# A change to a kernel

A Trainium2 kernel in raw Bass. Each change is traced through the code before it is run; then its result is given, and at the end why.

## The inputs

From the reference program:

~~~python
kernel_name = 'mk_hybrid_d1_jaxref_r8_d2a28d'
~~~

The reference program's inputs, by name, type and shape:

~~~text
L0_attn_a_x: float32 [32, 256, 128]
L0_attn_a_W_qkv: float32 [384, 128]
L0_attn_a_b_qkv: float32 [384]
L0_attn_a_W_out: float32 [128, 128]
L0_attn_a_b_out: float32 [128]
L0_attn_b_Wq: float32 [128, 128]
L0_attn_b_Wk: float32 [128, 128]
L0_attn_b_Wv: float32 [128, 128]
L0_attn_b_Wp: float32 [128, 128]
L0_attn_b_pos_emb_k: float32 [256, 8]
L0_ffn_gate_w: float32 [32, 128]
L0_ffn_gate_bias: float32 [32]
L0_ffn_w_gate: float32 [32, 64, 128]
L0_ffn_w_up: float32 [32, 64, 128]
L0_ffn_w_down: float32 [32, 128, 64]
L0_ffn_sh_gate: float32 [128, 128]
L0_ffn_sh_up: float32 [128, 128]
L0_ffn_sh_down: float32 [128, 128]
~~~

## The kernel

This version passes the check below. Parts that the changes do not touch are left out, as marked.

~~~python
import concourse.bass as bass
from concourse import mybir
from contextlib import ExitStack
BATCH, T, D = 32, 256, 128
P = 128
HALVES = T // P
H = 16
HD = D // H
TOPK = int(T * 0.3)
NE, NI = 32, 64
EB = NE * NI // P
NBLK = EB + 1
NG, GSZ = 8, NE // 8
# ... lines 14 to 16 left out
J = 16
A = T // J
HG = 8
VW = HD + 1
EPS = 1e-5
SCALE_A = float(D) ** -0.5
SCALE_B = float(HD) ** -0.5
# ... lines 24 to 26 left out
class Own:
    def __init__(self, eng, sem):
        self.eng, self.sem, self.n = eng, sem, 0
    def mark(self, ins):
        ins.then_inc(self.sem, 1)
        self.n += 1
        return self.n
    def need(self, n):
        self.eng.wait_ge(self.sem, n)
    def link(self, ins):
        self.need(self.mark(ins))
    def end(self):
        if self.n == 0:
            return
        self.need(self.n)
        self.eng.sem_clear(self.sem)
        self.n = 0
def build(nc, x, W_qkv, b_qkv, W_out, b_out, Wq, Wk, Wv, Wp, pos, gate_w, gate_bias,
# ... lines 45 to 49 left out
    AX = mybir.AxisListType.X
    ctx = ExitStack()
    with ctx:
        def sb(name, shape, dt=f32):
            return ctx.enter_context(nc.sbuf_tensor(name, shape, dt))
        def sem(name):
            return ctx.enter_context(nc.semaphore(name))
        bank = [ctx.enter_context(nc.psum_tensor(f"bank{i}", [P, 512], f32)) for i in range(8)]
        misc = bank[6:8]
        xres = sb("xres", [P, BATCH * HALVES, D])
        ident = sb("ident", [P, P])
# ... lines 61 to 67 left out
        wqT = sb("wqT", [P, D])
        wqT_a = sb("wqT_a", [P, D])
        wkT_a = sb("wkT_a", [P, D])
        wkT = sb("wkT", [P, D])
        wvbT = sb("wvbT", [P, D])
        wpT = sb("wpT", [P, D])
        px = sb("px", [P, T + (A - 1) * J])
        mask_h16 = sb("mask_h16", [P, H])
# ... lines 76 to 83 left out
        half_pow = sb("half_pow", [P, HALVES])
        eps_t = sb("eps_t", [P, HALVES])
        stats = sb("stats", [P, HALVES, 6])
        mv = sb("mv", [P, HALVES, 2])
        vareps = sb("vareps", [P, HALVES])
        rstd = sb("rstd", [P, HALVES])
        xn = sb("xn", [P, HALVES, D])
        xT = sb("xT", [P, T])
        mx = sb("mx", [P, HALVES, 8])
        mlast = sb("mlast", [P, HALVES, 8])
        nb = sb("nb", [P, 2, HALVES])
        work = sb("work", [P, HALVES, T])
        prob = sb("prob", [P, 2, HALVES, T])
        pT = sb("pT", [P, 2, HALVES, T])
        rinv = sb("rinv", [P, HALVES * H])
        onrm = sb("onrm", [P, HALVES, D])
        oT = sb("oT", [P, T])
        sctx = ctx.enter_context(ExitStack())
        def sb_setup(name, shape):
            return sctx.enter_context(nc.sbuf_tensor(name, shape, f32))
# ... lines 104 to 229 left out
        def norm_dve(dve, own, b, s):
            rows = xres[:, bass.ds(b * HALVES, HALVES), :]
# ... lines 232 to 242 left out
        def norm_pool(pool, own, b, s):
            pool.wait_ge(s["mv"], b + 1)
            own.link(pool.tensor_tensor(vareps[:, :], mv[:, :, 1], eps_t[:, :], ALU.add))
            pool.tensor_tensor(rstd[:, :], vareps[:, :], half_pow[:, :], ALU.pow).then_inc(s["rstd"], 1)
            own.end()
        def sems(tag, names):
            return {n: sem(f"{tag}_{n}") for n in names.split()}
# ... lines 250 to 257 left out
        def ab(name, shape, dt=f32):
            return actx.enter_context(nc.sbuf_tensor(name, shape, dt))
# ... lines 260 to 302 left out
        S = bank[0:3]
        PT = bank[3:5]
        O = bank[5]
        o_all = O[:, 0:HALVES * H * VW].rearrange("p (n w) -> p n w", w=VW)
        def runs(t, lag=0, n=GROUPS):
            return not isinstance(t, int) or 0 <= t - lag < n
        def wait(eng, sm, v):
            if not (isinstance(v, int) and v <= 0):
                eng.wait_ge(sm, v)
        M0, M1 = misc
        USES = ({"v": 0, "xT": -1, "oT": 2, "q0": -1, "q1": -1, "k0": -1, "k1": -1, "qn": -1},
                {"f0": 1, "n0": 2, "y": 2, "f1": 1, "n1": 1, "ktok": -1, "qtok": -1, "gram": -1, "mom": -1})
        def before(m, b, what):
            order = USES[m]
            first = sum(lag == -1 for lag in order.values())
# ... lines 318 to 326 left out
        def signs(t, what, tiles=GT):
# ... lines 328 to 351 left out
        with nc.Block() as block:
# ... lines 353 to 369 left out
                    pool.tensor_tensor(rstd[:, :], vareps[:, :], half_pow[:, :], ALU.pow).then_inc(s["rstd"], 1)
# ... lines 371 to 393 left out
            def _(pe):
# ... lines 395 to 400 left out
                def turn_x(b, n):
                    pe.wait_ge(s["xn"], b + 1)
                    use0(n)
                    for h in range(HALVES):
                        last = nc.tensor.transpose(M0[:, h * P:(h + 1) * P], xn[:, h, :], ident[:, :])
                    last.then_inc(s["m0"], 1)
                def project(m, n):
                    use0(n)
                    for j in range(2):
                        last = nc.tensor.matmul(M0[:, j * T:(j + 1) * T], wqkT[:, m // 2, 2 * (m % 2) + j, :],
                                                (xT if m < 2 else xTc)[:, :], start=True, stop=True)
                    last.then_inc(s["m0"], 1)
                def values(n):
                    use0(n)
                    for h in range(HALVES):
                        nc.tensor.matmul(M0[:, h * P:(h + 1) * P], xT[:, h * P:(h + 1) * P], wvT[:, :], start=True, stop=False)
                        last = nc.tensor.matmul(M0[:, h * P:(h + 1) * P], ones1[:, :], bv[:, :], start=False, stop=True)
                    last.then_inc(s["m0"], 1)
                def queries(n):
                    use0(n)
                    nc.tensor.matmul(M0[:, 0:T], wqT_a[:, :], xT[:, :], start=True, stop=True).then_inc(s["m0"], 1)
# ... lines 422 to 449 left out
                def scores(t, h, u):
                    g = 8 * (u % 2) + h
                    par = u // 2 % 2
                    wait(pe, s["evac"], GT * t + (-2, 0)[h] if h < 2 else GT * t + 2 * h - 4)
                    r = slice(PAD32 * (g % 4), PAD32 * (g % 4) + HD)
                    for i in range(HALVES):
                        last = nc.tensor.matmul(S[h % 3][:, i * T:(i + 1) * T], q4[r, par, g // 4, i * P:(i + 1) * P],
                                                k4[r, par, g // 4, :], start=True, stop=True)
                    last.then_inc(s["scores"], 1)
                scores(0, 0, 0)
                scores(0, 1, 0)
                def step(t, b, u):
# ... lines 462 to 467 left out
                        nc.tensor.matmul(M1[0:1, 0:GT], ones128[:, :], fail[:, :], start=True, stop=True).then_inc(s["m1"], 1)
                    def turn(h):
                        wait(pe, s["p"], 8 * (t - 2) + h + 1)
                        for i in range(HALVES):
                            for k in range(HALVES):
                                last = nc.tensor.transpose(PT[h % 2][:, k * T + i * P:k * T + (i + 1) * P],
                                                           prob[:, h % 2, i, k * P:(k + 1) * P], ident[:, :])
                        last.then_inc(s["pused"], 1)
                    def weigh(h):
# ... lines 477 to 492 left out
                    def turn_o():
                        pe.wait_ge(s["on"], t - 2)
                        use0(m0_before(bb, "oT"))
                        for i in range(HALVES):
                            last = nc.tensor.transpose(M0[:, i * P:(i + 1) * P], onrm[:, i, :], ident[:, :])
                        last.then_inc(s["m0"], 1)
                    def project_o():
                        wait(pe, s["m0c"], m0_before(bb, "oT") + 1)
                        use1(m1_before(bb, "y"))
                        for i in range(HALVES):
                            nc.tensor.matmul(M1[:, i * P:(i + 1) * P], oT[:, i * P:(i + 1) * P], woT[:, :], start=True, stop=False)
                            last = nc.tensor.matmul(M1[:, i * P:(i + 1) * P], ones1[:, :], bo[:, :], start=False, stop=True)
                        last.then_inc(s["m1"], 1)
# ... lines 506 to 533 left out
                    if even and front:
                        wait(pe, s["m0c"], m0_before(bb, "k1") + 1)
# ... lines 536 to 547 left out
            def _(act):
                own = Own(act, s["aown"])
                act.wait_ge(s["inid"], 32)
                def take_x(n):
                    wait(act, s["m0"], n + 1)
                    own.link(nc.scalar.activation(xT[:, :], M0[:, 0:T], ACT.Copy, accum_out=xsum[:, 0:1]))
                    own.link(nc.scalar.mul(xsum[:, 1:2], xsum[:, 0:1], -1.0 / T))
                    nc.scalar.activation(xTc[:, :], xT[:, :], ACT.Identity, bias=xsum[:, 1:2]).then_inc(s["m0c"], 1)
                def take_q(m, par, n):
                    wait(act, s["m0"], n + 1)
# ... lines 558 to 563 left out
                    last.then_inc(s["m0c"], 1)
                def take_v(slot, n):
                    wait(act, s["m0"], n + 1)
                    nc.scalar.copy(vaug4[:, slot, :, :, 0:HD].rearrange("p t h d -> p (t h) d"),
                                   M0[:, 0:T].rearrange("p (n d) -> p n d", d=HD)).then_inc(s["m0c"], 1)
                def take_qn(n):
                    wait(act, s["m0"], n + 1)
                    nc.scalar.activation(qnat[:, :], M0[:, 0:T], ACT.Identity, bias=bnat[:, 0:1]).then_inc(s["m0c"], 1)
# ... lines 572 to 576 left out
                def exponentials(t, h, u):
# ... lines 578 to 582 left out
                    last.then_inc(s["exp"], 1)
                def step(t, b, u):
# ... lines 585 to 594 left out
                    if runs(t, 3):
                        wait(act, s["pv"], 8 * (t - 2))
                        nc.scalar.copy(osum[:, :, :].rearrange("p c i -> p (c i)"), O[:, :]).then_inc(s["oc"], 1)
                    def copy_pt(h):
                        wait(act, s["pused"], 8 * (t - 2) + h + 1)
                        wait(act, s["pv"], 8 * (t - 2) + h - 1)
                        nc.scalar.copy(pT[:, h % 2, :, :].rearrange("p t i -> p (t i)"), PT[h % 2][:, :]).then_inc(s["pt"], 1)
# ... lines 602 to 605 left out
                    for h in range(9):
# ... lines 607 to 624 left out
                        if even and h == 3 and runs(bb, 2, BATCH):
                            wait(act, s["m0"], m0_before(bb, "oT") + 1)
                            nc.scalar.copy(oT[:, :], M0[:, 0:T]).then_inc(s["m0c"], 1)
# ... lines 628 to 636 left out
            def _(dve):
# ... lines 638 to 642 left out
                dve.wait_ge(s["ini"], 3)
                def statistics(b):
                    for h in range(HALVES):
                        n = own.mark(V.bn_stats(stats[:, h, :], xrow(b, h)))
                    own.need(n)
                    for h in range(HALVES):
                        n = V.bn_aggr(mv[:, h, :], stats[:, h, :])
                    n.then_inc(s["mv"], 1)
                def xrow(b, h):
                    if isinstance(b, int):
                        return xres[:, b * HALVES + h, :]
                    return xres[:, bass.ds(b * HALVES + h, 1), :].rearrange("p a d -> p (a d)")
                def normed(b):
                    dve.wait_ge(s["rstd"], b + 1)
                    for h in range(HALVES):
                        n = V.tensor_scalar(xn[:, h, :], xrow(b, h), mv[:, h, 0:1], rstd[:, h:h + 1], ALU.subtract, ALU.mult)
                    n.then_inc(s["xn"], 1)
                def take_k(n):
                    wait(dve, s["m1"], n + 1)
                    V.tensor_copy(ktok[:, :, :].rearrange("p i d -> p (i d)"), M1[:, 0:T]).then_inc(s["m1c"], 1)
                def take_qr(n):
                    wait(dve, s["m1"], n + 1)
                    V.tensor_copy(qtok[:, :, :].rearrange("p i d -> p (i d)"), M1[:, 0:T]).then_inc(s["m1c"], 1)
                def take_g(n):
                    wait(dve, s["m1"], n + 1)
                    V.tensor_tensor(gram[:, :], M1[:, 0:P], mask_bd[:, :, :].rearrange("p h d -> p (h d)"), ALU.mult).then_inc(s["m1c"], 1)
                def take_mom(b, n):
                    wait(dve, s["m1"], n + 1)
                    wait(dve, s["m1c"], n - 1)
                    V.tensor_tensor(prod[:, :, :].rearrange("p n d -> p (n d)"), M1[:, 0:T], qtok[:, :, :].rearrange("p i d -> p (i d)"),
                                    ALU.mult).then_inc(s["m1c"], 1)
                    wait(dve, s["m1c"], n + 1)
                    own.link(V.tensor_reduce(var[:, :], prod[:, :, :], AX, ALU.add))
                    V.tensor_scalar(var[:, :], var[:, :], 0.0, None, ALU.max).then_inc(s["var"], 1)
                def guess(b, par):
# ... lines 678 to 680 left out
                    dve.sem_inc(s["u0"], 2)
# ... lines 682 to 688 left out
                def step(t, b, u):
# ... lines 690 to 695 left out
                    def evac(h):
                        if not runs(t, -1):
                            return
                        wait(dve, s["scores"], 8 * (t + 1) + h + 1)
# ... lines 700 to 706 left out
                    def judge():
                        V.tensor_scalar(fail[:, :], fine[:, z2, :], -1.0, 1.0, ALU.mult, ALU.add).then_inc(s["failed"], 1)
# ... lines 709 to 726 left out
                    def move(k, done, prev, out):
                        if runs(t):
# ... lines 729 to 732 left out
                            V.tensor_tensor(out, prev, tmp[:, :], ALU.add).then_inc(s[done], 1)
                    def normalise():
                        n1 = m1_before(bb, "n0" if even else "n1")
                        wait(dve, s["m1"], n1 + 1)
# ... lines 737 to 739 left out
                        V.tensor_tensor(onrm[:, :, :].rearrange("p i (h d) -> p i h d", d=HD)[:, :, q:q + 8, :], sums[:, :, :, 0:HD],
                                        rinv8[:, :, :].unsqueeze(3).to_broadcast([P, HALVES, 8, HD]), ALU.mult).then_inc(s["m1c"], 1)
                        wait(dve, s["m1c"], n1 + 1)
                        dve.sem_inc(s["on"], 1)
                    def check_flags():
                        n1 = m1_before(bb, "f0" if even else "f1")
                        wait(dve, s["m1"], n1 + 1)
                        V.tensor_copy(flags[:, 0:GT], M1[0:1, 0:GT]).then_inc(s["m1c"], 1)
                        wait(dve, s["m1c"], n1 + 1)
                        own.link(V.tensor_reduce(flags[:, GT:GT + 1], flags[:, 0:GT], AX, ALU.max))
                        redo(dve, V, z2)
                        dve.sem_inc(s["okay"], 1)
                    def probabilities(h):
                        if not runs(t, 2):
                            return
                        wait(dve, s["exp"], 8 * (t - 2) + h + 1)
                        wait(dve, s["pused"], 8 * (t - 2) + h - 1)
# ... lines 757 to 765 left out
                    for h in range(8):
# ... lines 767 to 793 left out
                        if h == 6 and even and tail:
                            wait(dve, s["m1"], m1_before(bb, "y") + 1)
                            for i in range(HALVES):
                                n = V.tensor_tensor(xrow(bb - 2, i), xrow(bb - 2, i), M1[:, i * P:(i + 1) * P], ALU.add)
                            n.then_inc(s["m1c"], 1)
# ... lines 799 to 814 left out
                    if u == 3:
                        dve.sem_inc(s["gate"], 1)
# ... lines 817 to 852 left out
        m1 = sb("m1", [P, HALVES * NG])
# ... lines 854 to 861 left out
        def xrow(b, h):
            if isinstance(b, int):
                return xres[:, b * HALVES + h, :]
            return xres[:, bass.ds(b * HALVES + h, 1), :].rearrange("p a d -> p (a d)")
        def wait(eng, sm, v):
            if not (isinstance(v, int) and v <= 0):
                eng.wait_ge(sm, v)
        def experts(tag):
            s = sems(tag, "mv rstd xn m mc gu th gm hid lg comb yused own pown gate")
# ... lines 871 to 873 left out
            SLOT = {"p1": 0, "p2": 1, "p3": 3, "xT": 4, "p4": 5, "rt": 6, "p5": 7, "p6": 9, "p7": 11, "cT": 15, "p0": 16}
            AHEAD = ("xT", "rt", "cT", "p0")
            def use(b, what):
                order = [w for w in SLOT if not (isinstance(b, int) and b == BATCH - 1 and w in AHEAD)]
                return 4 + len(SLOT) * b + order.index(what)
# ... lines 879 to 891 left out
            with nc.Block() as block:
                @block.gpsimd
                def _(pool):
                    own = Own(pool, s["pown"])
                    def deviation(b):
                        pool.wait_ge(s["mv"], b + 1)
                        own.link(pool.tensor_tensor(vareps[:, :], mv[:, :, 1], eps_t[:, :], ALU.add))
                        pool.tensor_tensor(rstd[:, :], vareps[:, :], half_pow[:, :], ALU.pow).then_inc(s["rstd"], 1)
                    deviation(0)
                    own.end()
                    def batch(b, par, more):
                        for e in range(EB):
                            pool.wait_ge(s["mc"], 4 + len(SLOT) * b if e < 2 else use(b, f"p{e // 2}") + 1)
                            wait(pool, s["lg"], NBLK * b + e - 3 if e >= NBUF else NBLK * b + e - 4)
                            pool.wait_ge(s["gm"], products(b, e) + 1)
                            pool.tensor_tensor(hid[:, e % NBUF, :], g_m[:, e % NBUF, :],
                                               cbs[:, e // 2 % NBUF, e % 2 * T:(e % 2 + 1) * T], ALU.mult).then_inc(s["hid"], 1)
                            if e == 1 and more:
                                deviation(b + 1)
                    all_batches(pool, batch, own.end)
                @block.tensor
                def _(pe):
# ... lines 914 to 918 left out
                    def turn_x(b, n):
                        pe.wait_ge(s["xn"], b + 1)
                        wait(pe, s["mc"], n)
                        for h in range(HALVES):
                            last = nc.tensor.transpose(M[:, h * P:(h + 1) * P], xn[:, h, :], ident[:, :])
                        last.then_inc(s["m"], 1)
# ... lines 925 to 941 left out
                    def down(b, e, par):
                        if e == 0:
                            wait(pe, s["yused"], b - 1)
# ... lines 945 to 959 left out
                    def batch(b, par, more):
# ... lines 961 to 986 left out
                def _(act):
# ... lines 988 to 990 left out
                    def take(b, par, w, n):
# ... lines 992 to 1009 left out
                    def batch(b, par, more):
# ... lines 1011 to 1025 left out
                def _(dve):
# ... lines 1027 to 1029 left out
                    def statistics(b):
                        dve.sem_inc(s["gate"], 1)
                        for h in range(HALVES):
                            n = own.mark(V.bn_stats(stats[:, h, :], xrow(b, h)))
                        own.need(n)
                        for h in range(HALVES):
                            n = V.bn_aggr(mv[:, h, :], stats[:, h, :])
                        n.then_inc(s["mv"], 1)
                    def normed(b):
                        dve.wait_ge(s["rstd"], b + 1)
                        for h in range(HALVES):
                            n = V.tensor_scalar(xn[:, h, :], xrow(b, h), mv[:, h, 0:1], rstd[:, h:h + 1], ALU.subtract, ALU.mult)
                        n.then_inc(s["xn"], 1)
                    def router(b, n_rt):
# ... lines 1044 to 1052 left out
                        return [
# ... lines 1054 to 1061 left out
                            lambda: [V.tensor_tensor(gsc[:, :, 0:NG], m1[:, :].rearrange("p (h g) -> p h g", h=HALVES),
                                                     m2[:, :].rearrange("p (h g) -> p h g", h=HALVES), ALU.add)],
# ... lines 1064 to 1067 left out
                            lambda: [V.tensor_tensor(by_group, by_group, gm[:, :, :].unsqueeze(3).to_broadcast([P, HALVES, NG, GSZ]), ALU.mult)],
                            lambda: [V.tensor_scalar(sc_[:, :, :], sc_[:, :, :], 0.0, None, ALU.add)],
# ... lines 1070 to 1072 left out
                            lambda: [V.tensor_scalar(wsum[:, :], wsum[:, :], 1e-20, None, ALU.add)],
                            lambda: [V.reciprocal(wsum[:, :], wsum[:, :])],
                            lambda: [V.tensor_scalar(comb[:, h, :], comb[:, h, :], wsum[:, h:h + 1], 0.5 * ROUTED_SCALE, ALU.mult, ALU.mult) for h in H2],
                            lambda: [V.tensor_copy(pieces[:, :, 0, :], comb[:, :, :])],
                            lambda: [V.tensor_tensor(rest[:, :, :], comb[:, :, :], pieces[:, :, 0, :], ALU.subtract)],
                            lambda: [V.tensor_copy(pieces[:, :, 1, :], rest[:, :, :])],
                            lambda: [V.tensor_tensor(pieces[:, :, 2, :], rest[:, :, :], pieces[:, :, 1, :], ALU.subtract)],
                        ]
                    def run(f):
                        if own.n:
                            own.need(own.n)
                        for i in f():
                            own.mark(i)
                    def done():
                        own.need(own.n)
                        dve.sem_inc(s["comb"], 1)
                    statistics(0)
                    normed(0)
                    for f in router(0, 1):
                        run(f)
                    done()
                    own.end()
                    FIRST, EACH = 8, 4
                    def add_y(b, par):
                        dve.wait_ge(s["lg"], NBLK * (b + 1))
                        for h in range(HALVES):
                            n = V.tensor_tensor(xrow(b, h), xrow(b, h), Y[par][h][:, 0:D], ALU.add)
                        n.then_inc(s["yused"], 1)
                    def batch(b, par, more):
                        steps = router(b + 1, use(b, "rt")) if more else []
                        at = 0
                        for e in range(NBLK):
                            def some(k):
                                nonlocal at
                                if e >= FIRST:
                                    for _ in range(k):
                                        if at < len(steps):
                                            run(steps[at])
                                            at += 1
                            some(1)
                            g = GU[e % 3]
                            dve.wait_ge(s["th"], products(b, e) + 1)
                            wait(dve, s["gm"], products(b, e) - 1)
                            n = own.mark(V.scalar_tensor_tensor(g_s[:, e % 3, :], th[:, e % 3, :], 1.0, g[:, 0:T], ALU.add, ALU.mult))
                            some(1)
                            own.need(n)
                            if e < EB:
                                wait(dve, s["hid"], EB * b + e - 3)
                            else:
                                wait(dve, s["lg"], NBLK * b)
                            V.tensor_tensor(g_m[:, e % NBUF if e < EB else NBUF, :], g_s[:, e % 3, :], g[:, T:2 * T], ALU.mult).then_inc(s["gm"], 1)
                            some(EACH - 2)
                            if more and e == 0:
                                statistics(b + 1)
                            if more and e == 3:
                                normed(b + 1)
                            if at == len(steps) and at:
                                done()
                                steps, at = [], 0
                            if e == 2 and not (isinstance(b, int) and b == 0):
                                add_y(b - 1, 1 - par)
                    all_batches(dve, batch, own.end)
# ... lines 1135 to 1291 stand in the diff
            @block.sync
            def _(sp):
                for c in range(4):
                    n = BATCH * HALVES // 4
                    sp.dma_start(out_dram[:, c * n:(c + 1) * n, :], xres[:, c * n:(c + 1) * n, :]).then_inc(s_out, 16)
                sp.wait_ge(s_out, 16 * 4)
_INS = ['L0_attn_a_x', 'L0_attn_a_W_qkv', 'L0_attn_a_b_qkv', 'L0_attn_a_W_out', 'L0_attn_a_b_out',
        'L0_attn_b_Wq', 'L0_attn_b_Wk', 'L0_attn_b_Wv', 'L0_attn_b_Wp', 'L0_attn_b_pos_emb_k',
        'L0_ffn_gate_w', 'L0_ffn_gate_bias', 'L0_ffn_w_gate', 'L0_ffn_w_up', 'L0_ffn_w_down',
        'L0_ffn_sh_gate', 'L0_ffn_sh_up', 'L0_ffn_sh_down']
def kernel(**inputs):
    import numpy as _np
    import concourse.bacc as _bacc
    from concourse import mybir as _mybir
    from concourse.bass_utils import run_bass_kernel_spmd as _run
    nc = _bacc.Bacc("TRN2", target_bir_lowering=False, num_devices=1)
    arrays, args = {}, []
    for name in _INS:
        a = _np.ascontiguousarray(inputs[name])
        arrays[f"in_{name}_dram"] = a
        args.append(nc.dram_tensor(f"in_{name}_dram", a.shape, _mybir.dt.from_np(a.dtype), kind="ExternalInput").ap())
    args.append(nc.dram_tensor("out_0_dram", (BATCH, T, D), _mybir.dt.float32, kind="ExternalOutput").ap())
    build(nc, *args)
    r = _run(nc, [arrays], core_ids=[0])
    return r.results[0]["out_0_dram"]
~~~

## The check

Each version is built for the chip and then run in the instruction-level simulator with its race detector on. The run must end, and the outputs must be finite and agree with the reference within bounds. A version can fail by a data race, a semaphore race, a deadlock, NaN or inf, wrong values, a read of memory that it has not written, or a refusal by the build. The simulator fills memory that was never written with NaN and refuses most reads of bytes that still belong to an earlier tile. The race detector takes semaphore waits and drains, with what follows from them, as order. Queue order serves between TensorE's matmuls and transposes, except in the row-tile case below; on another engine it does not order a compute instruction's write after an earlier compute instruction's read, whatever the distance. It also counts as data races, when nothing orders them, two engines on one PSUM bank and 32-partition quadrant, reads included; two matmuls from different row tiles of one tiling mode into one bank and quadrant; and two Pool instructions in which different Q7 cores both read or both write the same 16 partitions, the cores being counted from each operand's start partition. A wait on an engine's compute instruction covers its earlier compute instructions. Most reads of SBUF or PSUM bytes last written under another tensor's name are refused, padding included.

## Change 1, to the kernel above

~~~diff
--- before.py
+++ after.py
@@ -1135,157 +1135,281 @@
                     add_y(BATCH - 1, 1)
                     dve.wait_ge(s["yused"], BATCH)
         experts("f1")
-        wqrep = sb("wqrep", [P, H, P])
-        vaug = sb("vaug", [P, HALVES, H, VW])
-        q1 = sb("q1", [P, A, HG, J])
-        q2 = sb("q2", [P, A, H, J])
-        qTb = sb("qTb", [P, T])
-        kTb = sb("kTb", [P, T])
-        pTb = sb("pTb", [P, 2, HALVES, HG, P])
-        mxb = sb("mxb", [P, 2, HALVES])
-        s = sems("b", "mv rstd xn tr cp yused q1 rep q2 scores nmax sdve sact pused pt pv on y own pown gate2 vini")
+        bctx = ctx.enter_context(ExitStack())
+        def bb_(name, shape):
+            return bctx.enter_context(nc.sbuf_tensor(name, shape, f32))
+        wqrep = bb_("wqrep", [P, H, P])
+        vaug = bb_("vaug", [P, 2, HALVES, H, VW])
+        q1 = bb_("q1", [P, 2, A, HG, J])
+        q2 = bb_("q2", [P, A, H, J])
+        xTb = bb_("xTb", [P, T])
+        qTb = bb_("qTb", [P, T])
+        kTb = bb_("kTb", [P, 2, T])
+        pTb = bb_("pTb", [P, 2, HALVES, HG, P])
+        mxb = bb_("mxb", [P, 2, HALVES])
+        s = sems("b", "mv rstd xn m0 m0c m1 m1c q1 scores smax nmax exp pused pt pv on yused ini own pown gate")
         PAIRS = H
+        S = bank[0:2]
+        PT = bank[2:4]
+        O = bank[4]
+        M0, M1 = bank[5], bank[6]
+        o_all = O[:, 0:HALVES * H * VW].rearrange("p (n w) -> p n w", w=VW)
+        SLOT0 = {"xT'": 5, "qk'": 6, "oT": 6, "v'": 7}
+        SLOT1 = {"r5": 0, "r6": 2, "r7": 4, "y": 7, "r0'": 8, "r1'": 9, "r2'": 10, "r3'": 12, "r4'": 14}
+        FIRST0, FIRST1 = 3, 5
+        def use(slots, first, b, what):
+            static = isinstance(b, int)
+            order = [w for w in slots if not (static and (b == 0 and w in ("oT", "y") or b == BATCH - 1 and w[-1] == "'"))]
+            return first + len(slots) * b - (0 if static and b == 0 else 1) + order.index(what)
+        def batches(eng, batch, end):
+            batch(0, 0, False, True)
+            end()
+            with eng.Fori(0, BATCH // 2 - 1) as i:
+                for v in range(2):
+                    batch(i * 2 + (1 + v), (1 + v) % 2, True, True)
+                    end()
+            batch(BATCH - 1, 1, True, False)
+            end()
+        LAST0 = use(SLOT0, FIRST0, BATCH - 1, "oT") + 1
+        LAST1 = use(SLOT1, FIRST1, BATCH - 1, "y") + 1
         with nc.Block() as block:
             @block.gpsimd
             def _(pool):
                 own = Own(pool, s["pown"])
-                with pool.Fori(0, BATCH) as b:
-                    norm_pool(pool, own, b, s)
+                def deviation(b):
+                    pool.wait_ge(s["mv"], b + 1)
+                    own.link(pool.tensor_tensor(vareps[:, :], mv[:, :, 1], eps_t[:, :], ALU.add))
+                    pool.tensor_tensor(rstd[:, :], vareps[:, :], half_pow[:, :], ALU.pow).then_inc(s["rstd"], 1)
+                    own.end()
+                deviation(0)
+                with pool.Fori(0, BATCH - 1) as b:
+                    deviation(b + 1)
             @block.tensor
             def _(pe):
-                pe.sem_inc(s["pv"], 2)
-                pe.sem_inc(s["pused"], 2)
-                with pe.Fori(0, BATCH) as b:
+                def turn_x(b, n):
                     pe.wait_ge(s["xn"], b + 1)
+                    wait(pe, s["m0c"], n)
                     for h in range(HALVES):
-                        last = nc.tensor.transpose(misc[0][:, h * P:(h + 1) * P], xn[:, h, :], ident[:, :])
-                    last.then_inc(s["tr"], 1)
-                    pe.wait_ge(s["yused"], b + 1)
-                    pe.wait_ge(s["cp"], 4 * b + 1)
-                    nc.tensor.matmul(misc[1][:, 0:T], wqT[:, :], xT[:, :], start=True, stop=True)
-                    nc.tensor.matmul(misc[1][:, T:2 * T], wkT[:, :], xT[:, :], start=True, stop=True).then_inc(s["tr"], 1)
+                        last = nc.tensor.transpose(M0[:, h * P:(h + 1) * P], xn[:, h, :], ident[:, :])
+                    last.then_inc(s["m0"], 1)
+                def project(n):
+                    wait(pe, s["m0c"], n)
+                    nc.tensor.matmul(M0[:, 0:T], wqT[:, :], xTb[:, :], start=True, stop=True)
+                    nc.tensor.matmul(M0[:, T:2 * T], wkT[:, :], xTb[:, :], start=True, stop=True).then_inc(s["m0"], 1)
+                def values(n):
+                    wait(pe, s["m0c"], n)
                     for h in range(HALVES):
-                        last = nc.tensor.matmul(misc[0][:, h * P:(h + 1) * P], xT[:, h * P:(h + 1) * P], wvbT[:, :], start=True, stop=True)
-                    last.then_inc(s["tr"], 1)
-                    for r in range(H // 2):
-                        if r >= 2:
-                            pe.wait_ge(s["q2"], H // 2 * b + r - 1)
+                        last = nc.tensor.matmul(M0[:, h * P:(h + 1) * P], xTb[:, h * P:(h + 1) * P], wvbT[:, :], start=True, stop=True)
+                    last.then_inc(s["m0"], 1)
+                def repeat(r, n):
+                    wait(pe, s["m1c"], n)
+                    for i in range(2):
+                        last = nc.tensor.matmul(M1[:, i * T:(i + 1) * T], wqrep[:, 2 * r + i, :], xTb[:, :], start=True, stop=True)
+                    last.then_inc(s["m1"], 1)
+                def scores(b, u, par):
+                    wait(pe, s["exp"], PAIRS * b + u - 1)
+                    hg = u // 8
+                    for i in range(2):
+                        a = 8 * ((u // 4) % 2) + 2 * (u % 4) + i
+                        o = S[u % 2][:, i * T:(i + 1) * T]
+                        r = slice(64 * hg, 64 * hg + 64)
+                        nc.tensor.matmul(o, q1[r, par, a, :, :], kTb[r, par, :], start=True, stop=False)
+                        last = nc.tensor.matmul(o, q2[:, a, hg * HG:(hg + 1) * HG, :], px[:, (A - 1 - a) * J:(A - 1 - a) * J + T],
+                                                start=False, stop=True)
+                    last.then_inc(s["scores"], 1)
+                def turn(b, u):
+                    pe.wait_ge(s["exp"], PAIRS * b + u + 1)
+                    wait(pe, s["pt"], PAIRS * b + u - 1)
+                    for t in range(HALVES):
                         for i in range(2):
-                            last = nc.tensor.matmul(PT[r % 2][:, i * T:(i + 1) * T], wqrep[:, 2 * r + i, :], xT[:, :], start=True, stop=True)
-                        last.then_inc(s["rep"], 1)
-                    pe.wait_ge(s["q2"], H // 2 * b + H // 2)
-                    pe.wait_ge(s["q1"], b + 1)
-                    pe.wait_ge(s["cp"], 4 * b + 3)
-                    def scores(u):
-                        pe.wait_ge(s["sdve"], PAIRS * b + u + 1)
-                        pe.wait_ge(s["sact"], PAIRS * b + u + 1)
-                        hg = u // 8
-                        for i in range(2):
-                            a = 8 * ((u // 4) % 2) + 2 * (u % 4) + i
-                            o = S[u % 3][:, i * T:(i + 1) * T]
-                            r = slice(64 * hg, 64 * hg + 64)
-                            nc.tensor.matmul(o, q1[r, a, :, :], kTb[r, :], start=True, stop=False)
-                            last = nc.tensor.matmul(o, q2[:, a, hg * HG:(hg + 1) * HG, :], px[:, (A - 1 - a) * J:(A - 1 - a) * J + T],
-                                                    start=False, stop=True)
-                        last.then_inc(s["scores"], 1)
-                    def weigh(g):
+                            o = PT[u % 2][:, t * T:(t + 1) * T].rearrange("p (h i j) -> p h i j", h=HG, i=2)[:, :, i, :]
+                            last = nc.tensor.transpose(o, prob[:, u % 2, i, t * P:(t + 1) * P], ident[:, :])
+                    last.then_inc(s["pused"], 1)
+                def weigh(b, par, g, j):
+                    if j == 0:
                         pe.wait_ge(s["pt"], PAIRS * b + 4 * g + 4)
-                        hg, i = g // 2, g % 2
-                        for h in range(HG):
-                            for t in range(HALVES):
-                                o = (i * H + hg * HG + h) * VW
-                                last = nc.tensor.matmul(O[:, o:o + VW], pTb[:, g % 2, t, h, :], vaug[:, t, hg * HG + h, :],
-                                                        start=(t == 0), stop=(t == HALVES - 1))
+                    if g == 0 and j == 0:
+                        wait(pe, s["on"], b)
+                    hg, i = g // 2, g % 2
+                    for h in (2 * j, 2 * j + 1):
+                        for t in range(HALVES):
+                            o = (i * H + hg * HG + h) * VW
+                            last = nc.tensor.matmul(O[:, o:o + VW], pTb[:, g % 2, t, h, :], vaug[:, par, t, hg * HG + h, :],
+                                                    start=(t == 0), stop=(t == HALVES - 1))
+                    if j == 3:
                         last.then_inc(s["pv"], 1)
-                    for u in range(3):
-                        scores(u)
+                def turn_o(b, n):
+                    pe.wait_ge(s["on"], b + 1)
+                    wait(pe, s["m0c"], n)
+                    for i in range(HALVES):
+                        last = nc.tensor.transpose(M0[:, i * P:(i + 1) * P], onrm[:, i, :], ident[:, :])
+                    last.then_inc(s["m0"], 1)
+                def project_o(n0, n1):
+                    pe.wait_ge(s["m0c"], n0)
+                    wait(pe, s["m1c"], n1)
+                    for i in range(HALVES):
+                        last = nc.tensor.matmul(M1[:, i * P:(i + 1) * P], oT[:, i * P:(i + 1) * P], wpT[:, :], start=True, stop=True)
+                    last.then_inc(s["m1"], 1)
+                turn_x(0, 0)
+                project(1)
+                values(2)
+                pe.wait_ge(s["ini"], 2)
+                for r in range(5):
+                    repeat(r, r)
+                pe.wait_ge(s["m1c"], 4)
+                pe.wait_ge(s["q1"], 1)
+                pe.wait_ge(s["m0c"], 3)
+                scores(0, 0, 0)
+                scores(0, 1, 0)
+                def batch(b, par, prev, more):
                     for u in range(PAIRS):
-                        pe.wait_ge(s["sact"], PAIRS * b + u + 4)
-                        if u >= 2:
-                            pe.wait_ge(s["pt"], PAIRS * b + u - 1)
-                        for t in range(HALVES):
-                            for i in range(2):
-                                o = PT[u % 2][:, t * T:(t + 1) * T].rearrange("p (h i j) -> p h i j", h=HG, i=2)[:, :, i, :]
-                                last = nc.tensor.transpose(o,
-                                                           prob[:, u % 2, i, t * P:(t + 1) * P], ident[:, :])
-                        last.then_inc(s["pused"], 1)
-                        if u + 3 < PAIRS:
-                            scores(u + 3)
-                        if u % 4 == 1 and u > 4:
-                            weigh(u // 4 - 1)
-                    weigh(3)
-                    pe.wait_ge(s["on"], b + 1)
-                    for i in range(HALVES):
-                        last = nc.tensor.transpose(misc[0][:, i * P:(i + 1) * P], onrm[:, i, :], ident[:, :])
-                    last.then_inc(s["tr"], 1)
-                    pe.wait_ge(s["cp"], 4 * b + 4)
-                    for i in range(HALVES):
-                        last = nc.tensor.matmul(misc[1][:, i * P:(i + 1) * P], oT[:, i * P:(i + 1) * P], wpT[:, :], start=True, stop=True)
-                    last.then_inc(s["y"], 1)
+                        g, j = (u - 5) // 4, (u - 5) % 4
+                        if u >= 5:
+                            weigh(b, par, g, j)
+                        elif prev:
+                            weigh(b - 1, 1 - par, *((2, 3) if u == 0 else (3, u - 1)))
+                        for w in [w for w, at in SLOT0.items() if at == u]:
+                            if w == "oT" and prev:
+                                turn_o(b - 1, use(SLOT0, FIRST0, b, w))
+                            elif w[-1] == "'" and more:
+                                n = use(SLOT0, FIRST0, b, w)
+                                {"xT'": lambda: turn_x(b + 1, n), "qk'": lambda: project(n), "v'": lambda: values(n)}[w]()
+                        for w in [w for w, at in SLOT1.items() if at == u]:
+                            if w == "y":
+                                if prev:
+                                    project_o(use(SLOT0, FIRST0, b, "oT") + 1, use(SLOT1, FIRST1, b, w))
+                            elif more or w[-1] != "'":
+                                repeat(int(w[1]), use(SLOT1, FIRST1, b, w))
+                        turn(b, u)
+                        if u == PAIRS // 2 - 2:
+                            pe.wait_ge(s["m1c"], use(SLOT1, FIRST1, b, "r7") + 1)
+                        if u == PAIRS - 2 and more:
+                            pe.wait_ge(s["m1c"], use(SLOT1, FIRST1, b, "r3'") + 1)
+                            pe.wait_ge(s["q1"], b + 2)
+                            pe.wait_ge(s["m0c"], use(SLOT0, FIRST0, b, "v'") + 1)
+                        if u + 2 < PAIRS:
+                            scores(b, u + 2, par)
+                        elif more:
+                            scores(b + 1, u + 2 - PAIRS, 1 - par)
+                batches(pe, batch, lambda: None)
+                for g, j in ((2, 3), (3, 0), (3, 1), (3, 2), (3, 3)):
+                    weigh(BATCH - 1, 1, g, j)
+                turn_o(BATCH - 1, LAST0)
+                project_o(LAST0 + 1, LAST1)
             @block.scalar
             def _(act):
-                act.sem_inc(s["sact"], 3)
-                act.wait_ge(s["vini"], 1)
-                with act.Fori(0, BATCH) as b:
-                    act.wait_ge(s["tr"], 4 * b + 1)
-                    nc.scalar.copy(xT[:, :], misc[0][:, 0:T]).then_inc(s["cp"], 1)
-                    act.wait_ge(s["tr"], 4 * b + 2)
-                    nc.scalar.copy(qTb[:, :], misc[1][:, 0:T])
-                    nc.scalar.copy(kTb[:, :], misc[1][:, T:2 * T]).then_inc(s["cp"], 1)
-                    act.wait_ge(s["tr"], 4 * b + 3)
-                    nc.scalar.copy(vaug[:, :, :, 0:HD].rearrange("p t h d -> p (t h) d"),
-                                   misc[0][:, 0:T].rearrange("p (n d) -> p n d", d=HD)).then_inc(s["cp"], 1)
+                def take(par, w, n):
+                    act.wait_ge(s["m0"], n + 1)
+                    if w == "xT'":
+                        i = nc.scalar.copy(xTb[:, :], M0[:, 0:T])
+                    elif w == "qk'":
+                        nc.scalar.copy(kTb[:, par, :], M0[:, T:2 * T])
+                        i = nc.scalar.copy(qTb[:, :], M0[:, 0:T])
+                    elif w == "v'":
+                        i = nc.scalar.copy(vaug[:, par, :, :, 0:HD].rearrange("p t h d -> p (t h) d"),
+                                           M0[:, 0:T].rearrange("p (n d) -> p n d", d=HD))
+                    else:
+                        i = nc.scalar.copy(oT[:, :], M0[:, 0:T])
+                    i.then_inc(s["m0c"], 1)
+                act.wait_ge(s["ini"], 1)
+                take(0, "xT'", 0)
+                take(0, "qk'", 1)
+                take(0, "v'", 2)
+                def batch(b, par, prev, more):
                     for u in range(PAIRS):
                         act.wait_ge(s["nmax"], PAIRS * b + u + 1)
-                        act.wait_ge(s["pused"], PAIRS * b + u + 1)
+                        wait(act, s["pused"], PAIRS * b + u - 1)
                         for i in range(2):
-                            last = nc.scalar.activation(prob[:, u % 2, i, :], S[u % 3][:, i * T:(i + 1) * T], ACT.Exp,
+                            last = nc.scalar.activation(prob[:, u % 2, i, :], S[u % 2][:, i * T:(i + 1) * T], ACT.Exp,
                                                         bias=nb[:, u % 2, i:i + 1], scale=SCALE_B)
-                        last.then_inc(s["sact"], 1)
-                    act.wait_ge(s["tr"], 4 * b + 4)
-                    nc.scalar.copy(oT[:, :], misc[0][:, 0:T]).then_inc(s["cp"], 1)
+                        last.then_inc(s["exp"], 1)
+                        for w in [w for w, at in SLOT0.items() if at == u]:
+                            if prev if w == "oT" else more:
+                                take(1 - par, w, use(SLOT0, FIRST0, b, w))
+                batches(act, batch, lambda: None)
+                take(0, "oT", LAST0)
             @block.vector
             def _(dve):
                 own = Own(dve, s["own"])
                 V = nc.vector
-                V.memset(vaug[:, :, :, :], 1.0).then_inc(s["vini"], 1)
+                V.memset(vaug[:, :, :, :, :], 1.0).then_inc(s["ini"], 1)
                 V.tensor_copy(wqrep[:, :, :].rearrange("p h (j d) -> p h j d", d=HD),
-                              wqT[:, :].rearrange("p (h d) -> p h d", d=HD).unsqueeze(2).to_broadcast([P, H, J, HD])).then_inc(s["yused"], 1)
-                dve.sem_inc(s["sdve"], 3)
-                with dve.Fori(0, BATCH) as b:
-                    norm_dve(dve, own, b, s)
-                    for r in range(H // 2):
-                        dve.wait_ge(s["rep"], H // 2 * b + r + 1)
-                        V.tensor_tensor(q2[:, :, 2 * r:2 * r + 2, :].rearrange("p a h j -> p h a j"),
-                                        PT[r % 2][:, :].rearrange("p (h a j) -> p h a j", h=2, a=A),
-                                        mask_h16[:, :].unsqueeze(1).unsqueeze(1).to_broadcast([P, 2, A, J]), ALU.mult).then_inc(s["q2"], 1)
-                    dve.wait_ge(s["cp"], 4 * b + 2)
-                    V.tensor_tensor(q1[:, :, :, :], qTb[:, :].rearrange("p (a j) -> p a j", j=J).unsqueeze(2).to_broadcast([P, A, HG, J]),
+                              wqT[:, :].rearrange("p (h d) -> p h d", d=HD).unsqueeze(2).to_broadcast([P, H, J, HD])).then_inc(s["ini"], 1)
+                def statistics(b):
+                    dve.sem_inc(s["gate"], 1)
+                    for h in range(HALVES):
+                        n = own.mark(V.bn_stats(stats[:, h, :], xrow(b, h)))
+                    own.need(n)
+                    for h in range(HALVES):
+                        n = V.bn_aggr(mv[:, h, :], stats[:, h, :])
+                    n.then_inc(s["mv"], 1)
+                def normed(b):
+                    dve.wait_ge(s["rstd"], b + 1)
+                    for h in range(HALVES):
+                        n = V.tensor_scalar(xn[:, h, :], xrow(b, h), mv[:, h, 0:1], rstd[:, h:h + 1], ALU.subtract, ALU.mult)
+                    n.then_inc(s["xn"], 1)
+                def mask(r, n):
+                    dve.wait_ge(s["m1"], n + 1)
+                    V.tensor_tensor(q2[:, :, 2 * r:2 * r + 2, :].rearrange("p a h j -> p h a j"),
+                                    M1[:, :].rearrange("p (h a j) -> p h a j", h=2, a=A),
+                                    mask_h16[:, :].unsqueeze(1).unsqueeze(1).to_broadcast([P, 2, A, J]), ALU.mult).then_inc(s["m1c"], 1)
+                def by_head(par, n):
+                    dve.wait_ge(s["m0c"], n + 1)
+                    V.tensor_tensor(q1[:, par, :, :, :], qTb[:, :].rearrange("p (a j) -> p a j", j=J).unsqueeze(2).to_broadcast([P, A, HG, J]),
                                     mask_h8[:, :].unsqueeze(1).unsqueeze(3).to_broadcast([P, A, HG, J]), ALU.mult).then_inc(s["q1"], 1)
-                    def copy_pt(u):
-                        dve.wait_ge(s["pused"], PAIRS * b + u + 3)
-                        if u % 4 == 0:
-                            dve.wait_ge(s["pv"], 4 * b + u // 4 + 1)
-                        V.tensor_copy(pTb[:, (u // 4) % 2, :, :, 2 * J * (u % 4):2 * J * (u % 4 + 1)],
-                                      PT[u % 2][:, :].rearrange("p (t h r) -> p t h r", t=2, h=HG)).then_inc(s["pt"], 1)
-                    for u in range(PAIRS):
-                        dve.wait_ge(s["scores"], PAIRS * b + u + 1)
-                        V.tensor_reduce(mxb[:, u % 2, :], S[u % 3][:, :].rearrange("p (i t) -> p i t", i=2), AX, ALU.max).then_inc(s["sdve"], 1)
-                        dve.wait_ge(s["sdve"], PAIRS * b + u + 4)
-                        V.tensor_scalar(nb[:, u % 2, :], mxb[:, u % 2, :], -SCALE_B, None, ALU.mult).then_inc(s["nmax"], 1)
-                        if u >= 1:
-                            copy_pt(u - 1)
-                    copy_pt(PAIRS - 1)
-                    dve.wait_ge(s["pv"], 4 * b + 6)
+                def copy_pt(b, u, g, v):
+                    dve.wait_ge(s["pused"], PAIRS * b + u + 1)
+                    if v == 0:
+                        wait(dve, s["pv"], 4 * b + g - 1)
+                    V.tensor_copy(pTb[:, g % 2, :, :, 2 * J * v:2 * J * (v + 1)],
+                                  PT[u % 2][:, :].rearrange("p (t h r) -> p t h r", t=2, h=HG)).then_inc(s["pt"], 1)
+                def normalise(b):
+                    dve.wait_ge(s["pv"], 4 * b + 4)
                     own.link(V.reciprocal(rinv[:, :], o_all[:, :, HD]))
                     V.tensor_tensor(onrm[:, :, :].rearrange("p i (h d) -> p (i h) d", d=HD), o_all[:, :, 0:HD],
                                     rinv[:, :].unsqueeze(2).to_broadcast([P, HALVES * H, HD]), ALU.mult).then_inc(s["on"], 1)
-                    dve.wait_ge(s["y"], b + 1)
-                    rows = xres[:, bass.ds(b * HALVES, HALVES), :]
-                    V.tensor_tensor(rows, rows, misc[1][:, 0:T].rearrange("p (i d) -> p i d", i=HALVES), ALU.add).then_inc(s["yused"], 1)
-                    dve.wait_ge(s["yused"], b + 2)
-                    dve.sem_inc(s["gate2"], 1)
-                    own.end()
+                def add_y(b, n):
+                    dve.wait_ge(s["m1"], n + 1)
+                    for h in range(HALVES):
+                        i = V.tensor_tensor(xrow(b, h), xrow(b, h), M1[:, h * P:(h + 1) * P], ALU.add)
+                    i.then_inc(s["m1c"], 1)
+                statistics(0)
+                normed(0)
+                by_head(0, 1)
+                for r in range(5):
+                    mask(r, r)
+                own.end()
+                def batch(b, par, prev, more):
+                    for u in range(PAIRS):
+                        dve.wait_ge(s["scores"], PAIRS * b + u + 1)
+                        V.tensor_reduce(mxb[:, u % 2, :], S[u % 2][:, :].rearrange("p (i t) -> p i t", i=2), AX, ALU.max).then_inc(s["smax"], 1)
+                        dve.wait_ge(s["smax"], PAIRS * b + u + 1)
+                        V.tensor_scalar(nb[:, u % 2, :], mxb[:, u % 2, :], -SCALE_B, None, ALU.mult).then_inc(s["nmax"], 1)
+                        if u >= 1:
+                            copy_pt(b, u - 1, (u - 1) // 4, (u - 1) % 4)
+                        elif prev:
+                            copy_pt(b - 1, PAIRS - 1, 3, 3)
+                        if u == 0 and more:
+                            statistics(b + 1)
+                        if u == 2 and more:
+                            normed(b + 1)
+                        if u == 5 and prev:
+                            normalise(b - 1)
+                        if u == 7 and more:
+                            by_head(1 - par, use(SLOT0, FIRST0, b, "qk'"))
+                        for w in [w for w, at in SLOT1.items() if at == u]:
+                            if w == "y":
+                                if prev:
+                                    add_y(b - 1, use(SLOT1, FIRST1, b, w))
+                            elif more or w[-1] != "'":
+                                mask(int(w[1]), use(SLOT1, FIRST1, b, w))
+                batches(dve, batch, own.end)
+                copy_pt(BATCH - 1, PAIRS - 1, 3, 3)
+                normalise(BATCH - 1)
+                add_y(BATCH - 1, LAST1)
+                dve.wait_ge(s["m1c"], LAST1 + 1)
+                own.end()
+        bctx.close()
         experts("f2")
         s_out = sem("s_out")
         with nc.Block() as block:
~~~

### Trace

1. Hunks in order.
- Buffers: `wqrep`, `vaug`, `q1`, `q2`, `xTb`, `qTb`, `kTb`, `pTb`, `mxb` move to `bctx`. `vaug`, `q1` and `kTb` gain a 2-slot dimension, and `xTb` is new.
- Banks: `S` is 0-1, `PT` 2-3, `O` 4, `M0` 5, `M1` 6.
- Semaphores: a new set of 20 names, plus the `use` numbering and the `batches` driver.
- Pool: `deviation` runs one batch ahead.
- PE, ACT and DVE: batch b carries the tail of b-1 and the front of b+1.
- `bctx.close()` comes before `experts("f2")`.

2. Driver. `batch(0,0,False,True)`, then `i*2+(1+v)` for i 0..14 gives b=1..30 with par 1,0, then b=31 with par 1. Every batch appears once and parity alternates.

3. M0 numbers. Setup uses 0,1,2. For b=0, `oT` is dropped, so xT', qk', v' are 3,4,5. For b=1: 3+4-1=6, so xT' 6, qk' 7, oT 8, v' 9. b=30 gives 122..125; b=31 keeps only oT: 3+124-1=126. `LAST0`=127. PE visits u=5,6,6,7 in dict order, and ACT does the same. The numbers are gapless.

4. M1 numbers. Setup is 0..4. b=0 without y is 5..12. b=1 starts at 5+9-1=13. b=30 starts at 274 and ends at 282. b=31 has r5,r6,r7,y at 283..286. `LAST1`=287, and the final `add_y` waits m1≥288, which `project_o` supplies. Only PE raises m0 and m1, only ACT m0c, only DVE m1c, so no wait has two possible suppliers.

5. Does `q2`, which has one slot, get overwritten while scores still read it? Row r covers heads 2r,2r+1; u 0..7 reads heads 0-7 and u 8..15 reads heads 8-15. r0' at u=8: `mask` follows the DVE wait scores≥16b+9, so scores 7 has finished. r4' at u=14 writes heads 8,9 while scores(b,15) reads them. That scores was issued at the end of PE u=13, before `repeat` r4' at u=14. The PE page says matmuls complete in program order, and `mask` waits m1≥n+1, so it has finished.
Forward: scores(b,8), issued at PE u=6, sits behind `pe.wait_ge(s["m1c"], use(... "r7") + 1)`; scores(b+1,0) at u=14 sits behind r3'. r4..r7 of b+1 come before its u=8. Ordered both ways.

6. `xTb`, one slot. The last reader for b is r7 at PE u=4; `turn_x` for b+1 is at u=5, and ACT writes only after its m0. Readers `project`, `values` and r0' follow PE's m0c wait for xT'. At setup `project(1)` waits m0c≥1. Closed.

7. `kTb`, `qTb`, `q1`, `vaug`. ACT writes `kTb[1-par]` at u=6 of b; the last readers are scores of b-1, long finished through scores→nmax. `qTb` is read by `by_head` at u=7 and rewritten one batch later, after ACT waits on later nmax counts. `q1[1-par]` is written at u=7; its readers, scores(b-1,·), ended before scores≥16b+1. `vaug[1-par]` held b-1, whose last `weigh` is PE u=4; `values` at u=7 precedes ACT's write. The ones column comes from the memset before `ini`≥1, and PE meets `wqrep` through `ini`≥2. Both increments are DVE's, in order.

8. S, nb, prob. scores(u) waits exp≥16b+u-1, so exp(u-2) has left S[u%2]. The DVE reduce of u-2 preceded its nmax, hence exp. ACT reads bank S[u%2] only after nmax(u), so DVE and ACT never read it together. `mxb` and `nb` rewrites at u follow scores(u), hence exp(u-2). `prob[u%2]` waits pused≥16b+u-1, turn(u-2). At the boundary, scores(b+1,0) waits exp≥16b+15. Good.

9. PT and pTb. turn(u) waits pt≥16b+u-1, copy(u-2). `copy_pt` at v=0 waits pv≥4b+g-1, which is weigh(g-2). g=0 of b=5: pv≥19, batch 4's g=2, raised at PE u=0 of batch 5; the copy is at DVE u=1. g=1 at DVE u=5 needs pv≥20, raised at PE u=4. g=2 at DVE u=9 needs 21, raised at PE u=8. All are earlier than their need.

10. O and normalise. `normalise(b-1)` at DVE u=5 waits pv≥4b, raised at PE u=4. weigh(b,0,0) at PE u=5 waits on≥b, so bank 4 is not shared. `turn_o` at u=6 waits on≥b. `onrm` and `rinv` are rewritten one batch later, after `add_y` waited on `project_o`, which follows `turn_o`. `oT` is rewritten after m0 of a `turn_o` issued after the previous `project_o`. M1: `project_o` waits r7's mask, and r0' at u=8 waits `add_y`.

11. Is there a circular wait around u=5..8? PE u=5 turn_x needs xn (DVE u=2). ACT u=5 issues exp before taking xT'. PE u=6 project needs that take, and turn_o needs ACT's qk' take; ACT's exp(6) comes earlier, fed by scores(6) from PE u=4. DVE u=7 runs reduce(7), copy(6), `by_head` (ACT u=6) and `add_y` (PE u=7). PE u=7 needs exp(7), from nmax(7), issued before `by_head`. Then r0' needs `add_y`. No cycle.
At u=14 the PE needs r3' (DVE u=12), q1≥b+2 (u=7) and v' (ACT u=7). Setup: PE waits m1c per repeat; DVE masks after `by_head(0,1)`, m0c≥2, which ACT supplies. Runs.

12. Norm chain. `bn_stats` for b+1 rewrites `stats` after `bn_aggr` of b; between them DVE waited rstd≥b+1, which Pool raised after mv≥b+1. `mv` and `rstd` are rewritten after `normed(b)` through xn, turn_x and later m0c waits. Pool's `vareps` rewrite waits mv≥b+2, and DVE had waited rstd of the previous pow. `own.end()` waits for the count, then clears, on the sole engine that uses the semaphore; Python's `n` restarts at 0 before every loop body. No stray increment crosses a clear.

13. PSUM accumulation. Each `start=True` clears bits of its bank, but every pair (q1 then q2; t=0 then t=1) is adjacent on that bank, so no open group loses its bits. q1's 64-row tiles change half only at u=8, after the exp wait.

14. Operands and space. `mask` and `add_y` each have one PSUM input; fp32 throughout. Pool touches no PSUM. Growth is q1 8 KiB, vaug 1152 B, xTb 1 KiB and kTb 1 KiB, about 11 KiB. The base sizes are left out, so the total cannot be formed.

15. Tail. After b=31: five weighs finish g=2,3, with (3,0) waiting pt≥512 from the trailing `copy_pt`. normalise pv≥128, turn_o at 127, take `oT`, project_o m0c≥128, add_y 287. Matches.

16. Weighing. No fault survived. The riskiest access is `mask` r4' over `q2` heads that scores(b,15) reads; `dve.wait_ge(s["m1"], n + 1)`, on a repeat issued after that scores, closes it. The forecast is a pass.

Verdict before the run: it passes the check (chance of passing: 84 in 100).

### Result

The version passed the check.

## Why change 1 passed

A near version deadlocked:

~~~text
DeadlockException: Deadlock detected!
simulate(): machine quiescent with 8 timeline(s) still parked — deadlock:
  Core 0: PE waits for ACT, ACT waits for DVE, DVE waits for PE.
  The program has branches, so an instruction said to be still to come may never run.
  Core 0: PE is stuck at I-22845 (EventSemaphore, just before kernel.py:1226): b_exp (Sem170) is 18 and must be >= 19. ACT I-23884 (Activation, kernel.py:1323) adds 1 on each pass of its loop, and ACT is stuck in that loop at I-23894; 47 more instructions would add to it.
[cut]
~~~

From that version to this one:

~~~diff
--- before.py
+++ after.py
@@ -1267,6 +1267,6 @@
                         if u >= 5:
                             weigh(b, par, g, j)
-                        elif u >= 1 and prev:
-                            weigh(b - 1, 1 - par, 3, u - 1)
+                        elif prev:
+                            weigh(b - 1, 1 - par, *((2, 3) if u == 0 else (3, u - 1)))
                         for w in [w for w, at in SLOT0.items() if at == u]:
                             if w == "oT" and prev:
@@ -1293,6 +1293,6 @@
                             scores(b + 1, u + 2 - PAIRS, 1 - par)
                 batches(pe, batch, lambda: None)
-                for j in range(4):
-                    weigh(BATCH - 1, 1, 3, j)
+                for g, j in ((2, 3), (3, 0), (3, 1), (3, 2), (3, 3)):
+                    weigh(BATCH - 1, 1, g, j)
                 turn_o(BATCH - 1, LAST0)
                 project_o(LAST0 + 1, LAST1)
~~~

The easiest thing to break was the skewed weighing. From u=5, batch b issues only 11 of its 16 pieces, ending at (2,2). The other five spill into the next batch's u=0 to 4. `weigh` raises `pv` only at `if j == 3`, so all four groups count only if (2,3) is among the spilled pieces. `*((2, 3) if u == 0 else (3, u - 1))` supplies it, and the closing list does so for the last batch.

The near version had `elif u >= 1 and prev`, so (2,3) was never issued. After batch 0, `pv` stands at 2. In batch 1 at u=1, DVE issues nmax(1), then `copy_pt(b, 0, 0, 0)` waits pv≥4·1+0-1=3. The next piece able to raise `pv` is (3,3), at PE u=4. ACT completes 18 exponentials and lacks the nineteenth nmax. At u=2, `turn` needs exp≥16+2+1=19. That matches "is 18 and must be >= 19" and the printed cycle PE, ACT, DVE; the exact DVE wait is likely, since the message does not print it.

The rule comes from the code: every `pv` threshold assumes four increments per batch, issued before the DVE wait that needs them.

On a chip. No chip run of this version is shown, and a pass in the simulator leaves that open.

The trace in hindsight. The forecast was right. Step 9 decided it: at b=5 it matches pv≥19 to group 2 of batch 4, raised at PE u=0 and needed at DVE u=1, which is exactly the increment that the near version lacked. Step 15 closes the same piece for the last batch, with five weighs and pv≥128.

False: step 1, "a new set of 20 names"; the string holds 21. Step 13's "change half only at u=8" is also incomplete: the half changes back at u=0 of the next batch, where `scores(b+1,0)` waits exp≥16b+15, so nothing breaks.

The other numbers recount correctly, including `LAST0` 127, `LAST1` 287, the final m1≥288 and about 11 KiB of growth.

Step 14 rested on left-out lines for the SBUF total; the pass settles it for the build and the simulator. Step 16 named the `q2` rewrite as riskiest; it is properly closed, but the near version broke at the weighing.

To carry over. When a loop's tail work is spread into the next iteration, list every (group, piece) pair over both iterations, and check that each piece carrying the increment is issued before the wait that counts it, in the loop and in the epilogue.
